# A change to a kernel

A Trainium2 kernel in raw Bass. Each change is traced through the code before it is run; then its result is given, and at the end why.

## The inputs

The reference program's inputs, by name, type and shape:

~~~text
x: float32 [8, 512, 256]
ctx_768: float32 [8, 64, 192]
L0_xattn_ln1_w: float32 [256]
L0_xattn_ln1_b: float32 [256]
L0_xattn_ln2_w: float32 [192]
L0_xattn_ln2_b: float32 [192]
L0_xattn_ln3_w: float32 [256]
L0_xattn_ln3_b: float32 [256]
L0_xattn_Wq: float32 [256, 256]
L0_xattn_Wkv: float32 [192, 512]
L0_xattn_Wproj: float32 [256, 256]
L0_xattn_bproj: float32 [256]
L0_xattn_W1: float32 [256, 1024]
L0_xattn_b1: float32 [1024]
L0_xattn_W2: float32 [1024, 256]
L0_xattn_b2: float32 [256]
L1_xattn_Wq1: float32 [256, 1024]
L1_xattn_Wk1: float32 [256, 1024]
L1_xattn_Wv1: float32 [256, 1024]
L1_xattn_Wo1: float32 [1024, 256]
L1_xattn_bo1: float32 [256]
L1_xattn_Wq2: float32 [256, 1024]
L1_xattn_Wk2: float32 [192, 1024]
L1_xattn_Wv2: float32 [192, 1024]
L1_xattn_Wo2: float32 [1024, 256]
L1_xattn_bo2: float32 [256]
L1_xattn_Wp: float32 [256, 2048]
L1_xattn_bp: float32 [2048]
L1_xattn_Wf: float32 [1024, 256]
L1_xattn_bf: float32 [256]
L1_xattn_g1: float32 [256]
L1_xattn_b1: float32 [256]
L1_xattn_g2: float32 [256]
L1_xattn_b2: float32 [256]
L1_xattn_g3: float32 [256]
L1_xattn_b3: float32 [256]
~~~

## The kernel

This version passes the check below. Parts that the changes do not touch are left out, as marked.

~~~python
import numpy as np
import concourse.bass as bass
from concourse import mybir
from concourse.alu_op_type import AluOpType as ALU
from contextlib import ExitStack
from dataclasses import dataclass
FP = mybir.dt.float32
FR = mybir.dt.float32r
ACT = mybir.ActivationFunctionType
AX = mybir.AxisListType
NB, NT, C, CC, NK, FF = 8, 512, 256, 192, 64, 1024
EPS = 1e-5
P_LN1W, P_LN1B, P_LN2W, P_LN2B, P_LN3W, P_LN3B = 0, 2, 4, 6, 8, 10
# ... lines 14 to 20 stand in the diff
    j = np.arange(512)[None, :]
# ... lines 22 to 28 left out
        self.sem, self.base, self.step = sem, base, step
    def __call__(self, i):
        return self.base + self.step * (i + 1)
class Steps(Event):
# ... lines 33 to 35 left out
    def next(self):
        self.n += 1
        return self.n - 1
# ... lines 39 to 41 left out
    def wait_ge(self, event, i):
        value = event(i)
        if i < 0 or self.passed.get(event.sem.name, 0) >= value:
            return
        self.passed[event.sem.name] = value
        self.eng.wait_ge(event.sem, value)
# ... lines 48 to 65 left out
class Area:
    def __init__(self, a, size, base=0):
        self.a, self.size, self.at = a, size, base
    def take(self, *dims):
        off = self.at
        self.at += int(np.prod(dims))
        assert self.at <= self.size, (self.at, self.size)
        return shaped(self.a, off, dims)
    def pair(self, *dims):
        return self.take(*dims), self.take(*dims)
# ... lines 76 to 79 left out
def build(nc, x, ctx_in, par, con, bias, wts, out):
    es = ExitStack()
    with es:
        R = es.enter_context(nc.sbuf_tensor("R", [128, NR], FR))
        F = es.enter_context(nc.sbuf_tensor("F", [128, NF], FP))
        PS = es.enter_context(nc.psum_tensor("PS", [128, 4096], FP))
        xs = nc.dram_tensor("xs", [NB, NT, C], FP, kind="Internal").ap()
# ... lines 87 to 100 left out
        pool, sp = Engine(nc.gpsimd), Engine(nc.sync)
# ... lines 102 to 120 left out
        ra, fa = Area(R, NR), Area(F, NF)
        ident, prm = fa.take(128), fa.take(NPAR)
        ve, rstd, mhalf = fa.take(4), fa.take(4), fa.take(4)
# ... lines 124 to 129 stand in the diff
        slot = [ra.take(4096) for _ in range(4)]
        par_in, const_in, bias_in = event("par_in", 2, 16), event("const_in", 3, 16), event("bias_in", 5, 16)
        x_in = [event(f"x_in{i}", 0, 16) for i in range(5)]
        x_out = [event(f"x_out{i}", 0, 16) for i in range(5)]
# ... lines 134 to 139 left out
        ln_tr, ln_aff = event("ln_tr", 41), event("ln_aff", 82)
        ln_nh, ln_nl = event("ln_nh", 40), event("ln_nl", 40)
        ln_nh.base = ln_nl.base = -1
        x_bias = event("x_bias", 40)
# ... lines 144 to 168 stand in the diff
        def ln_stats(k, src, n):
            dve.wait_ge(par_in, 1)
            for q in range(4):
                m = nc.vector.bn_stats(stt[:, q, :], src[:, q, 0:n])
            m.then_inc(dve_step.sem, 1)
            dve.wait_ge(dve_step, dve_step.next())
            for q in range(4):
                m = nc.vector.bn_aggr(mv[:, q, :], stt[:, q, :])
            m.then_inc(dve_step.sem, 1)
# ... lines 178 to 185 stand in the diff
            nc.gpsimd.tensor_tensor(rstd, ve, mhalf, ALU.pow).then_inc(ln_rstd.sem, 1)
        def ln_scale(k, src, n):
            dve.wait_ge(ln_rstd, k)
            dve.wait_ge(ln_nl, k - 1)
            for q in range(4):
                m = nc.vector.tensor_scalar(xt[:, q, 0:n], src[:, q, 0:n], mv[:, q, 0:1], rstd[:, q:q + 1],
# ... lines 192 to 198 stand in the diff
                                    ).then_inc(x_bias.sem, 1)
        def ln_transpose(k, b0):
            pe.wait_ge(ln_unit, k)
            transposes(bank(b0), xt, 0)
            transposes(bank(b0 + 1), xt, 1).then_inc(ln_tr.sem, 1)
        def ln_affine(k, wcol, bcol, b0):
            act.wait_ge(ln_tr, k)
            for h in range(2):
                act_copy(xf[:, h, :], bank(b0 + h), scale=prm[:, wcol + h:wcol + h + 1],
                         bias=prm[:, bcol + h:bcol + h + 1]).then_inc(ln_aff.sem, 1)
        def ln_split_dve(k, b):
            dve.wait_ge(ln_aff, 2 * k + 1)
            nc.vector.tensor_copy(ns[b % 2][0], xf).then_inc(ln_nh.sem, 1)
            dve.wait_ge(ln_nh, k)
            dve_rest(ns[b % 2][1], xf, ns[b % 2][0]).then_inc(ln_nl.sem, 1)
        def ln_split_pool(k, to):
            pool.wait_ge(ln_aff, 2 * k + 1)
            pool_copy(to[0], xf).then_inc(ln_nh.sem, 1)
            pool.wait_ge(ln_nh, k)
            pool_rest(to[1], xf, to[0]).then_inc(ln_nl.sem, 1)
        def place(key):
            at = {"w1": 1, "w2": 2, "q1": 0, "k1": 3, "v1": 1, "o1": 2, "q2": 0, "k2": 3, "v2": 1, "o2": 2}
# ... lines 221 to 247 left out
        def wait_weights(queue, *keys):
            for job in every:
                if job.key in keys:
                    queue.wait_ge(w_lo_pool if job.by_pool else w_lo_dve, job.rest)
        def sp_weight(jobs, i):
            if i >= len(jobs):
                return
            before = [j for j in jobs[:i] if j.port == jobs[i].port]
            if before:
                sp.wait_ge(w_lo_pool if before[-1].by_pool else w_lo_dve, before[-1].rest)
            nc.sync.dma_start(jobs[i].stage, jobs[i].src).then_inc(w_in[jobs[i].port].sem, 16)
        def dve_weight(job):
            dve.wait_ge(w_in[job.port], job.load)
            nc.vector.tensor_copy(job.hi, job.stage).then_inc(w_hi.sem, 1)
            dve_weight_rest(job)
        def act_weight(job):
            act.wait_ge(w_in[job.port], job.load)
            act_copy(job.hi, job.stage).then_inc(w_hi.sem, 1)
        def dve_weight_rest(job):
            if not job.by_pool:
                dve.wait_ge(w_hi, job.number)
                dve_rest(job.lo, job.stage, job.hi).then_inc(w_lo_dve.sem, 1)
        def pool_weight(job):
            if job.by_pool:
                pool.wait_ge(w_hi, job.number)
                pool_rest(job.lo, job.stage, job.hi).then_inc(w_lo_pool.sem, 1)
        def ok(v, n):
            return 0 <= v < n
        with nc.sbuf_tensor("R1", [128, 20992], FR) as r, nc.sbuf_tensor("F1", [128, NALL - 20992], FP) as g:
            ra, fa = Area(r, 20992), Area(g, NALL - 20992)
# ... lines 278 to 286 left out
            SQ1, SR1 = [fa.take(32) for _ in range(2)], [fa.take(32) for _ in range(2)]
            M1 = fa.take(4, 128)
            OF1, SF1, RS1 = [fa.take(NT) for _ in range(2)], fa.take(NT), fa.take(NT)
            q1_s, k1_s, v1_s = [[ra.pair(*d) for _ in range(3)] for d in ((NT,), (512,), (4, 128))]
            nm1 = ra.take(NT)
            P1 = ra.pair(4, NT)
            yn = P1[0][:, 0:2, :], P1[0][:, 2:4, :]
            o1_s = [(slot[3][:, 1024 * i:1024 * i + 512], slot[3][:, 1024 * i + 512:1024 * i + 1024]) for i in range(4)]
# ... lines 295 to 304 stand in the diff
            pst3 = [wk[:, 1024 * i:1024 * i + 1024] for i in range(2)]
            OA, OB = wk[:, 2048:2560], wk[:, 2560:3072]
# ... lines 307 to 324 stand in the diff
            ra, fa = Area(r, 22528), Area(g, NALL - 22528)
            kt5, vb5 = [ra.pair(NT) for _ in range(2)], [ra.pair(8, 128) for _ in range(2)]
            gs5, vs5 = [ra.take(8, 512) for _ in range(2)], [ra.take(8, 512) for _ in range(2)]
            stage5 = fa.take(8 * 512)
            cT = ns[1]
        XB = [X1, X0, X0, X4]
        g0 = jobs_of(("k2", "q2", "v2", "o2"), stage5)
        g1 = jobs_of(("kv", "q", "proj"), stage1)
        g2 = jobs_of(("w1", "w2"), w12_stage)
        g3 = jobs_of(("q1", "k1", "v1"), pst1[1])
        g4 = jobs_of(("o1",), wk[:, 2048:3072])
        g5 = jobs_of(("p", "f"), w4_stage, 1)
# ... lines 337 to 347 left out
        def sp_products():
# ... lines 349 to 354 left out
            for p in range(8):
                sp.wait_ge(g5_lo, 2 * p + 1)
                nc.sync.dma_start(gd[:, :, p, :].rearrange("b p w -> p b w"), f32(gs5[p % 2])).then_inc(g5_out[p % 2].sem, 16)
                sp.wait_ge(vw5_lo, 4 * p + 3)
# ... lines 359 to 651 left out
        def act_attention0():
            act.wait_ge(ln_tr, 0)
            for k, n in ((0, 128), (1, 64)):
                act_copy(xf[0:n, k, :], bank(k)[0:n, :], scale=prm[0:n, P_LN2W + k:P_LN2W + k + 1],
                         bias=prm[0:n, P_LN2B + k:P_LN2B + k + 1]).then_inc(ln_aff.sem, 1)
# ... lines 657 to 705 left out
        def dve_attention0():
# ... lines 707 to 737 left out
            for s in loop0:
# ... lines 739 to 783 left out
                if ok(e, N0) and e % 2 == 1:
                    b = e // 2
                    for half in range(2):
                        xv = X1[b % 4][:, 2 * half:2 * half + 2, :]
# ... lines 788 to 929 left out
        def act_mlp():
            for n in range(NM + 2):
                b, m_ = divmod(n, 8)
                if n < NM:
                    act.wait_ge(up_mm, n)
                    act.wait_ge(h_lo, n - 3)
                    nc.scalar.activation(mlp0_hf[n % 3], bank(n % 4), ACT.Gelu,
                                         bias=prm[:, P_FB1 + m_:P_FB1 + m_ + 1]).then_inc(gelu.sem, 1)
# ... lines 938 to 942 left out
        def dve_mlp():
            for n in range(NM + 2):
# ... lines 945 to 952 left out
                if n >= 2 and (n - 2) % 8 == 7:
# ... lines 954 to 956 left out
                    for i in range(2):
                        xv = X0[b2 % 2][:, 2 * i:2 * i + 2, :]
# ... lines 959 to 994 left out
        def after_mlp(queue):
            queue.wait_ge(down_mm, NM - 1)
            queue.wait_ge(gelu, NM - 1)
            queue.wait_ge(w_lo_dve, [j.rest for j in g3 if not j.by_pool][-1])
            queue.wait_ge(w_lo_pool, [j.rest for j in g3 if j.by_pool][-1])
            queue.wait_ge(h_lo, NM - 1)
            for b in (6, 7):
                queue.wait_ge(x_out[b % 2], store_no[1, b])
        N3 = 8 * NB
# ... lines 1004 to 1011 left out
        v3_mm, v3_hi, v3_lo = event("v_mm", N3), event("v_hi", N3), event("v_lo", N3)
        b3_mm, b3_max = event("b_mm", 4 * N3), event("b_max", 4 * N3)
        nm3_mm, nm3_neg = event("nm_mm", N3), event("nm_neg", N3)
        c3_mm, e3 = event("c_mm", 4 * N3), event("exp", 4 * N3)
        p3_hi, p3_lo = event("p_hi", 4 * N3), event("p_lo", 4 * N3)
        d3_mm, d3_sum, d3_out = event("d_mm", 4 * N3), event("d_sum", N3), event("d_out", N3)
        rec3, mul3, o3_hi, o3_lo = event("rec", N3), event("o_mul", N3), event("o_hi", N3), event("o_lo", N3)
        o3_mm, o3_add = event("o_mm", N3), event("x_add", N3)
# ... lines 1020 to 1025 left out
        def sp_values(b):
# ... lines 1027 to 1037 stand in the diff
                for j in range(4):
                    if ok(d - 1, N3) and j == 0:
                        k, i = (d - 1) % 2, (d - 1) // 2
                        sp.wait_ge(rec3, d - 1)
                        nc.sync.dma_start(sd[k][0:1024].rearrange("(p k) -> p k", k=8), SR3[k]).then_inc(out3[k].sem, 16)
                        sp.wait_ge(out3[k], i)
                        sp.wait_ge(mul3, d - 2)
                        for h in range(2):
                            nc.sync.dma_start(RS3[64 * h:64 * h + 64, :], sd[k][512 * h:512 * h + 512]
                                              .partition_broadcast(64)).then_inc(in3[k].sem, 16)
                    if ok(d, N3) and j == 3:
                        sp.wait_ge(d3_sum, d)
                        sp.wait_ge(rec3, d - 2)
# ... lines 1051 to 1053 left out
                    if j == 1 and ok(e, N3) and e % 8 == 7:
                        sp_store(2, e // 8, xs, o3_add, e)
                    if s == 0:
                        sp_weight(g4, 2 * j + 2)
# ... lines 1058 to 1073 stand in the diff
                kk = slice(128 * j, 128 * j + 128)
                if part == 0:
# ... lines 1076 to 1080 left out
                    pe.wait_ge(e3, 4 * t + j - 1)
                    for h in range(2):
                        nc.tensor.matmul(bank(h), ka[i][h][:, kk], qa[i][h], start=True, stop=False)
                else:
                    pe.wait_ge(nm3_neg, t)
# ... lines 1086 to 1088 left out
            def project(u, n):
# ... lines 1090 to 1093 left out
                if n == 0:
                    pe.wait_ge(o3_add, last_o3(u - 4))
# ... lines 1096 to 1099 left out
            def project_v(u):
                b, p = divmod(u - u % 2, 8)
                wait_weights(pe, "v1")
                pe.wait_ge(nm3_neg, u - 1)
# ... lines 1104 to 1108 left out
                m.then_inc(v3_mm.sem, 1)
# ... lines 1110 to 1118 left out
            def values(d, j):
# ... lines 1120 to 1128 left out
                m.then_inc(d3_mm.sem, 1)
            def output(e, half, bk):
                pe.wait_ge(o3_lo, e)
                wait_weights(pe, "o1")
                for q in (2 * half, 2 * half + 1):
                    o = bank(bk)[:, 256 * (q % 2):256 * (q % 2) + 256]
                    for i in range(2):
# ... lines 1136 to 1145 stand in the diff
                    if ok(u, N3) and j == 0:
# ... lines 1147 to 1157 left out
                    if ok(u, N3) and j >= 2:
                        if j == 2:
                            pe.wait_ge(v3_lo, u)
                            pe.wait_ge(o3_add, last_o3(s - 3) + 1)
                            pe.wait_ge(b3_max, 4 * u - 1)
                        else:
                            pe.wait_ge(b3_max, 4 * u + 1)
                            if norm:
                                pe.wait_ge(ln_aff, 2 * (18 + b) + 1)
# ... lines 1167 to 1170 left out
                    if j % 2 == 1 and ok(e, N3) and e % 2 == 1:
                        if j == 3:
                            pe.wait_ge(b3_max, min(4 * u + 2, 4 * N3 - 1))
                            pe.wait_ge(o3_add, e - 3)
                            output(e, 0, 2)
# ... lines 1176 to 1185 stand in the diff
                        transposes(bank(6), M3, 0).then_inc(nm3_mm.sem, 1)
                    if ok(u, N3) and j in (1, 2):
# ... lines 1188 to 1200 stand in the diff
                act.wait_ge(qk_mm, 2 * u + n)
                if n == 0:
                    act.wait_ge(c3_mm, 4 * (u - 2) + 3)
                    for h in range(2):
                        act_copy(qa[i][h][top, :], src[64 * h:64 * h + 64, :])
                        act_copy(qa[i][h][low, :], src[64 * h:64 * h + 64, :]).then_inc(q3_hi.sem, 1)
                else:
                    for h in range(2):
                        act_copy(ka[i][h][top, :], src[64 * h:64 * h + 64, :]).then_inc(k3_hi.sem, 1)
            def exponent(t, j):
                n = 4 * t + j
# ... lines 1212 to 1217 stand in the diff
                for j in range(4):
# ... lines 1219 to 1224 left out
                    if ok(u, N3) and j == 1:
                        g = u // 2
                        act.wait_ge(v3_mm, u)
                        act.wait_ge(d3_mm, 4 * (2 * g - 3) + 3)
                        act.wait_ge(v3_set, 0)
                        src = bank(6).rearrange("p (t a e) -> p t a e", t=2, a=2)
# ... lines 1231 to 1234 left out
                    if ok(d, N3) and j == 3:
                        act.wait_ge(d3_mm, 4 * d + 3)
# ... lines 1237 to 1243 left out
                    if ok(u, N3) and j == 3:
                        act.wait_ge(nm3_mm, u)
                        act.wait_ge(c3_mm, 4 * (u - 2) + 3)
                        act.wait_ge(k3_clear, u % 2)
# ... lines 1248 to 1257 stand in the diff
                for h in range(2):
                    hs = src[64 * h:64 * h + 64, :]
# ... lines 1260 to 1280 left out
            def largest(u, q, b0):
                dve.wait_ge(b3_mm, 4 * u + q)
                dve.wait_ge(nm3_mm, u - 1)
# ... lines 1284 to 1293 stand in the diff
                    if ok(d - 1, N3) and j == 0:
# ... lines 1295 to 1304 left out
                    if ok(u, N3) and j == 1:
                        s_ = v3_s[(u // 2) % 2]
                        src = bank(6).rearrange("p (t a e) -> p t a e", t=2, a=2)
# ... lines 1308 to 1318 left out
                    if j % 2 == 1 and ok(e, N3) and e % 2 == 1:
                        half = int(j == 1)
                        xv = X0[e // 8 % 2][:, 2 * half:2 * half + 2, :]
                        dve.wait_ge(o3_mm, e - 1 + half)
                        dve.wait_ge(x_bias, 16 + e // 8)
                        if e % 8 > 1:
                            dve.wait_ge(o3_add, e - 3 + half)
                        nc.vector.tensor_tensor(xv, bank(7 if half else 2).rearrange("p (a c) -> p a c", a=2), xv, ALU.add
                                                ).then_inc(o3_add.sem, 1)
                    if ok(u, N3) and j in (1, 2):
                        largest(u, 2 * j - 2, 2)
# ... lines 1330 to 1352 stand in the diff
                            pool.wait_ge(k3_hi, 2 * u + h)
# ... lines 1354 to 1364 left out
                    if ok(t, N3):
                        pool.wait_ge(e3, 4 * t + j)
                        pool.wait_ge(d3_mm, 4 * (t - 1) + j)
                        pool_copy(P3[0][:, j, :], pst3[j % 2]).then_inc(p3_hi.sem, 1)
# ... lines 1369 to 1387 stand in the diff
            queue.wait_ge(ln_unit, 25)
            queue.wait_ge(x_bias, 24)
            queue.wait_ge(o3_add, N3 - 1)
            for b in (6, 7):
                queue.wait_ge(x_out[b % 2], store_no[2, b])
        N4, LAG = 4 * NB, 8
        loop4 = range(N4 + LAG + 1)
        sc_mm, sc_max, sc_sub = event("sc_mm", N4), event("sc_max", N4), event("sc_sub", N4)
        e4, s4, rec4, p4_mul = event("exp", N4), event("sum", N4), event("rec", N4), event("p_mul", N4)
        t4_mm, t4_hi, t4_lo = event("t_mm", 2 * N4), event("t_hi", 2 * N4), event("t_lo", 2 * N4)
        o4_mm, o4_add = event("o_mm", N4), event("x_add", N4)
        up4_mm, gelu4, gate4 = event("up_mm", NM), event("gelu", NM), event("gate", NM)
        h4_hi, h4_lo, down4_mm = event("h_hi", NM), event("h_lo", NM), event("down_mm", NM)
# ... lines 1401 to 1425 stand in the diff
                if i % 4 == 2 and 0 < b < NB - 1:
                    sp.wait_ge(o4_mm, 4 * b - 1)
# ... lines 1428 to 1435 stand in the diff
                pe.wait_ge(t4_lo, 2 * c + half - 1)
                for k in range(4):
                    pr = 4 * half + k
                    m = nc.tensor.transpose(bank(2)[:, 128 * k:128 * k + 128], E4[c % 3][:, 128 * pr:128 * pr + 128], ident)
                m.then_inc(t4_mm.sem, 1)
            def scores(c):
                b, q = divmod(c, 4)
# ... lines 1443 to 1449 stand in the diff
                    for k in range(2):
                        m = mm3(o, [v[:, k, 128 * q:128 * q + 128] for v in ns[b % 2]],
# ... lines 1452 to 1462 left out
            def up(n):
                b, m_ = divmod(n, 8)
                pe.wait_ge(ln_nl, number4["g", b])
# ... lines 1466 to 1473 left out
            def down(n):
                b, m_ = divmod(n, 8)
                pe.wait_ge(h4_lo, n)
# ... lines 1477 to 1482 stand in the diff
                            m_ == 0 and q % 2 == 0, m_ == 7, share=True)
# ... lines 1484 to 1489 stand in the diff
                    scores(i)
                if ok(c, N4):
# ... lines 1492 to 1495 left out
                    down(n - 1)
# ... lines 1497 to 1508 stand in the diff
                act.wait_ge(o4_mm, c - 1)
                act_copy(flat(PT[0][:, 4 * half:4 * half + 4, :]), bank(2)).then_inc(t4_hi.sem, 1)
            def gelus(n):
# ... lines 1512 to 1540 stand in the diff
            def turned(c, half):
                dve.wait_ge(t4_hi, 2 * c + half)
                dve_rest(flat(PT[1][:, 4 * half:4 * half + 4, :]), bank(2), flat(PT[0][:, 4 * half:4 * half + 4, :])
                         ).then_inc(t4_lo.sem, 1)
            def sums(c):
                dve.wait_ge(e4, c)
                nc.vector.tensor_reduce(sm4, heads(E4[c % 3]), AX.X, ALU.add).then_inc(s4.sem, 1)
                dve.wait_ge(s4, c)
                dve.wait_ge(p4_mul, c - 2)
                nc.vector.reciprocal(rc4[c % 2], sm4).then_inc(rec4.sem, 1)
# ... lines 1551 to 1557 stand in the diff
            def gates(n):
# ... lines 1559 to 1563 left out
            def rests(n):
                dve.wait_ge(h4_hi, n)
# ... lines 1566 to 1571 stand in the diff
                    rests(n - 1)
                if ok(i - 1, N4):
                    sums(i - 1)
                if ok(i, N4):
# ... lines 1576 to 1581 stand in the diff
                if ok(n, NM):
                    gates(n)
                    rests(n)
                if n >= 8 and n % 8 == 0:
                    b = n // 8 - 1
                    dve.wait_ge(down4_mm, n - 1)
                    dve.wait_ge(x_bias, number4["g", b] - 1)
                    for k in range(2):
                        xv = X4[b % 5][:, 2 * k:2 * k + 2, :]
                        nc.vector.tensor_tensor(xv, bank(6 + k).rearrange("p (a c) -> p a c", a=2), xv, ALU.add
                                                ).then_inc(res4.sem, 1)
                if ok(c, N4):
                    b, q = divmod(c, 4)
                    dve.wait_ge(o4_mm, c)
                    dve.wait_ge(x_bias, number4["x", b] - 1)
                    nc.vector.tensor_tensor(X4[b % 5][:, q, :], bank(3)[:, 0:256], X4[b % 5][:, q, :], ALU.add
# ... lines 1598 to 1600 left out
# ... lines 1601 to 1610 stand in the diff
                pool.wait_ge(down4_mm, n - 2)
# ... lines 1612 to 1617 stand in the diff
                    nc.gpsimd.tensor_tensor(ev, ev, rc4[(i - 1) % 2].unsqueeze(2).to_broadcast([128, 16, 64]), ALU.mult
# ... lines 1619 to 1627 stand in the diff
                    kind, b, k = norm4[i]
                    pool.wait_ge(ln_unit, k)
                    pool.wait_ge(bias_in, 4)
                    xv = X4[b % 5]
                    nc.gpsimd.tensor_tensor(xv, xv, (brow if kind == "x" else brow4).unsqueeze(1).to_broadcast([128, 4, C]),
                                            ALU.add).then_inc(x_bias.sem, 1)
                if ok(n + 1, NM):
                    rounds(n + 1)
                if i in norm4:
                    if kind == "x":
                        pool.wait_ge(sc_mm, 4 * (b - 2) + 3)
                        ln_split_pool(k, ns[b % 2])
# ... lines 1640 to 1645 stand in the diff
            sp_products()
            after_products(sp)
# ... lines 1648 to 1655 stand in the diff
            after_products(pe)
# ... lines 1657 to 1664 stand in the diff
            after_products(act)
# ... lines 1666 to 1673 stand in the diff
            after_products(dve)
# ... lines 1675 to 1682 stand in the diff
            after_products(pool)
# ... lines 1684 to 1691 stand in the diff
# ... lines 1692 to 1718 left out
~~~

## The check

Each version is built for the chip and then run in the instruction-level simulator with its race detector on. The run must end, and the outputs must be finite and agree with the reference within bounds. A version can fail by a data race, a semaphore race, a deadlock, NaN or inf, wrong values, a read of memory that it has not written, or a refusal by the build. The simulator fills memory that was never written with NaN and refuses most reads of bytes that still belong to an earlier tile.

## Change 1, to the kernel above

~~~diff
--- before.py
+++ after.py
@@ -14,7 +14,7 @@
 P_G1, P_B1, P_G2, P_B2, P_G3, P_B3 = 12, 14, 16, 18, 20, 22
 P_FB1, P_FBP, NPAR = 24, 32, 48
 K_ID, K_M1, K_M2, K_S1, NCON = 0, 128, 640, 896, 1408
-NR, NF, NALL = 20480, 3552, 29128
+NR, NF, NALL = 20480, 3616, 29064
 def constants():
     c = np.zeros((128, NCON), np.float32)
     p = np.arange(128)[:, None]
@@ -124,6 +124,7 @@
         stt, mv = fa.take(4, 6), fa.take(4, 2)
         X0 = [fa.take(4, C) for _ in range(2)]
         brow = fa.take(C)
+        mx4, sm4, rc4 = fa.take(16), fa.take(16), [fa.take(16) for _ in range(2)]
         xt = fa.take(4, C)
         xf = xt.rearrange("p a b -> p (a b)").rearrange("p (a b) -> p a b", a=2)
         ns = [ra.pair(2, NT) for _ in range(2)]
@@ -144,25 +145,28 @@
         w_hi, w_lo_dve, w_lo_pool = event("w_hi", 0), event("w_lo_dve", 0), event("w_lo_pool", 0)
         def view(t, b):
             return t[b].rearrange("(p q) c -> p q c", p=128)
-        BUFS = (4, 2, 2, 5)
+        BUFS = ((0, 1, 2, 3), (0, 1), (0, 1), (0, 2, 3, 4, 1))
         load_no, store_no = {}, {}
+        def x_at(st, b):
+            return BUFS[st][b % len(BUFS[st])]
         n_load, n_store = [0, 1, 0, 0, 0], [0] * 5
         for st in range(4):
             for b in range(NB):
-                i = b % BUFS[st]
+                i = x_at(st, b)
                 load_no[st, b], store_no[st, b] = n_load[i], n_store[i]
                 n_load[i] += 1
                 n_store[i] += 1
+        def xbuf(st, b):
+            return XB[st][b % len(BUFS[st])]
         def sp_load(st, b, src):
-            i = b % BUFS[st]
+            i = x_at(st, b)
             sp.wait_ge(x_out[i], store_no[st, b] - 1)
             if st:
-                sp.wait_ge(x_out[b % BUFS[st - 1]], store_no[st - 1, b])
-            nc.sync.dma_start(XB[st][i], view(src, b)).then_inc(x_in[i].sem, 16)
+                sp.wait_ge(x_out[x_at(st - 1, b)], store_no[st - 1, b])
+            nc.sync.dma_start(xbuf(st, b), view(src, b)).then_inc(x_in[i].sem, 16)
         def sp_store(st, b, dst, added, n):
-            i = b % BUFS[st]
             sp.wait_ge(added, n)
-            nc.sync.dma_start(view(dst, b), XB[st][i]).then_inc(x_out[i].sem, 16)
+            nc.sync.dma_start(view(dst, b), xbuf(st, b)).then_inc(x_out[x_at(st, b)].sem, 16)
         def sp_bias(i):
             sp.wait_ge(x_bias, 8 * i - 1)
             nc.sync.dma_start(brow, bias[i].partition_broadcast(128)).then_inc(bias_in.sem, 16)
@@ -178,8 +182,8 @@
             dve.wait_ge(dve_step, dve_step.next())
             nc.vector.tensor_scalar(ve, mv[:, :, 1], EPS, None, ALU.add).then_inc(ln_var.sem, 1)
         def ln_x_stats(st, b):
-            dve.wait_ge(x_in[b % BUFS[st]], load_no[st, b])
-            ln_stats(1 + 8 * st + b, XB[st][b % BUFS[st]], C)
+            dve.wait_ge(x_in[x_at(st, b)], load_no[st, b])
+            ln_stats(1 + 8 * st + b, xbuf(st, b), C)
         def ln_pool_rstd(k):
             pool.wait_ge(ln_var, k)
             pool.wait_ge(mhalf_set, 0)
@@ -192,7 +196,7 @@
                                             ALU.subtract, ALU.mult)
             m.then_inc(ln_unit.sem, 1)
         def ln_add(queue, st, b):
-            xv = XB[st][b % BUFS[st]]
+            xv = xbuf(st, b)
             queue.wait_ge(ln_unit, 1 + 8 * st + b)
             queue.wait_ge(bias_in, st)
             queue.eng.tensor_tensor(xv, xv, brow.unsqueeze(1).to_broadcast([128, 4, C]), ALU.add
@@ -295,10 +299,11 @@
             w12_stage = fa.take(512)
             mlp0_hf = [pst1[0][:, 0:512], pst1[0][:, 512:1024], flat(m1f)]
             mlp0_hs = [(yd_all[:, 1024 * i:1024 * i + 512], yd_all[:, 1024 * i + 512:1024 * i + 1024]) for i in range(4)]
-        with nc.sbuf_tensor("R3", [128, 24700], FR) as r, nc.sbuf_tensor("F3", [128, NALL - 24700], FP) as g:
-            ra, fa = Area(r, 24700), Area(g, NALL - 24700)
+        with nc.sbuf_tensor("R3", [128, 24576], FR) as r, nc.sbuf_tensor("F3", [128, NALL - 24576], FP) as g:
+            ra, fa = Area(r, 24576), Area(g, NALL - 24576)
             ka, kb, qa, qb = [[[ra.take(NT) for _ in range(2)] for _ in range(2)] for _ in range(4)]
             v3_s = [ra.pair(4, 2, 192) for _ in range(2)]
+            p3_at = ra.at
             P3 = ra.pair(4, 2 * NT)
             o3_s = [ra.pair(NT) for _ in range(2)]
             wk = fa.take(6 * 512)
@@ -307,18 +312,19 @@
             RS3 = fa.take(NT)
             M3 = fa.take(4, 128)
             SQ3, SR3 = [fa.take(8) for _ in range(2)], [fa.take(8) for _ in range(2)]
-        with nc.sbuf_tensor("R4", [128, 20480], FR) as r, nc.sbuf_tensor("F4", [128, NALL - 20480], FP) as g:
-            ra, fa = Area(r, 20480), Area(g, NALL - 20480)
+        with (nc.sbuf_tensor("R4", [128, p3_at], FR) as r, nc.sbuf_tensor("F4", [128, 6144], FP) as g,
+              nc.sbuf_tensor("R5", [128, 6144], FR) as r2, nc.sbuf_tensor("F5", [128, NALL - p3_at - 12288], FP) as g2):
+            ra, fa = Area(r, p3_at), Area(g, 6144)
             p_w, f_w = ra.pair(2, 2 * FF), ra.pair(8, C)
+            h4 = [ra.pair(NT) for _ in range(2)]
+            E4, X4_own = [fa.take(1024) for _ in range(3)], [fa.take(4, C) for _ in range(3)]
+            X4 = [X0[0], *X4_own, X0[1]]
+            ra, fa = Area(r2, 6144), Area(g2, NALL - p3_at - 12288)
+            PT = ra.pair(8, 128)
             ns4 = [ra.pair(2, NT) for _ in range(2)]
-            PT = ra.pair(8, 128)
-            h4 = [ra.pair(NT) for _ in range(2)]
-            X4 = X0 + [fa.take(4, C) for _ in range(3)]
-            E4 = [fa.take(1024) for _ in range(3)]
             w4_stage = fa.take(2048)
             hf4, gf4 = [[w4_stage[:, 1024 * i + 512 * k:1024 * i + 512 * k + 512] for k in range(2)] for i in range(2)]
             brow4 = fa.take(C)
-            mx4, sm4, rc4 = fa.take(16), fa.take(16), [fa.take(16) for _ in range(2)]
             g_b = [shaped(slot[i], 0, (8, 2, 2, 128)) for i in (0, 3)]
             vw_b = [shaped(slot[i], 0, (8, 2, 256)) for i in (1, 2)]
         with nc.sbuf_tensor("R0", [128, 22528], FR) as r, nc.sbuf_tensor("F0", [128, NALL - 22528], FP) as g:
@@ -1027,11 +1033,15 @@
             nc.sync.dma_start(f32(slot[(1, 2)[b % 2]]), vd[b].rearrange("p a w -> p (a w)")).then_inc(v_in[b % 2].sem, 16)
         def tail3(s, j):
             return 4 * (s - (N3 - 1)) + j - 1
+        early4 = (4, 6)
+        def after3(b):
+            return (2, b + 1) if b + 1 < NB else (3, 0)
         def last_o3(e):
             return 2 * ((e - 1) // 2)
         def sp_attention1():
             sp_weight(g4, 0)
             sp_weight(g4, 1)
+            ahead = sp_attention2()
             for s in loop3:
                 d = s - 1
                 b, p = divmod(max(s, 0), 8)
@@ -1058,16 +1068,18 @@
                         sp_weight(g4, 2 * j + 3)
                     at = tail3(s, j)
                     if at == 0:
-                        sp_bias(3)
-                        sp_load(3, 0, xs)
-                    if at == 2:
                         sp.wait_ge(qk_mm, 2 * N3 - 1)
                         sp_keys(0)
-                    if at == 4:
                         sp.wait_ge(v3_mm, N3 - 1)
                         sp_values(0)
-                if s >= 0 and b + 1 < NB and p == 3:
-                    sp_load(2, b + 1, xs)
+                    if at in early4:
+                        next(ahead)
+                if ok(s, N3) and p == 3:
+                    if b + 1 == NB:
+                        sp_bias(3)
+                    sp_load(*after3(b), xs)
+            for _ in ahead:
+                pass
         def pe_attention1():
             def scores(t, j, part):
                 i = t % 2
@@ -1136,10 +1148,11 @@
                         m = mm3(o, [v[:, 128 * q:128 * q + 128] for v in o3_s[i]],
                                 [v[:, e % 8 - 1 + i, :] for v in W3o], i == 0, i == 1)
                 m.then_inc(o3_mm.sem, 1)
+            ahead = pe_attention2()
             for s in loop3:
                 t, u, d = s, s + 1, s - 1
                 b, p = divmod(max(t, 0), 8)
-                norm = t >= 0 and b + 1 < NB and p == 6
+                norm = ok(t, N3) and p == 6
                 for j in range(4):
                     if ok(t, N3):
                         scores(t, j, 0)
@@ -1176,10 +1189,6 @@
                         else:
                             pe.wait_ge(b3_max, min(4 * u - 1, 4 * N3 - 1))
                             pe.wait_ge(o3_add, e - 2)
-                            if tail3(s, j) > 8:
-                                pe.wait_ge(ln_aff, 2 * 25 + 1)
-                            elif tail3(s, j) > 0:
-                                pe.wait_ge(ln_aff, 2 * 24 + 1)
                             output(e, 1, 7)
                     if ok(u, N3) and j == 3:
                         pe.wait_ge(b3_max, 4 * u + 3)
@@ -1188,13 +1197,13 @@
                         if j == 2:
                             pe.wait_ge(b3_max, 4 * u)
                         largest(u, 2 * j - 2, 2)
-                    if tail3(s, j) == 8:
-                        pe.wait_ge(nm3_neg, N3 - 1)
-                        pe.wait_ge(o3_add, N3 - 3)
-                        ln_transpose(25, 6)
+                    if tail3(s, j) in early4:
+                        next(ahead)
                     if j == 2 and norm:
                         pe.wait_ge(b3_max, 4 * u + 1)
                         ln_transpose(18 + b, 6)
+            for _ in ahead:
+                pass
         def act_attention1():
             def project(u, n):
                 i, src = u % 2, bank(2 + n)
@@ -1212,6 +1221,7 @@
                 act.wait_ge(c3_mm, n)
                 act.wait_ge(p3_lo, n - 2)
                 nc.scalar.activation(pst3[n % 2], bank(0, 2), ACT.Exp, scale=0.125).then_inc(e3.sem, 1)
+            ahead = act_attention2()
             for s in loop3:
                 t, u, d = s, s + 1, s - 1
                 b, p = divmod(max(t, 0), 8)
@@ -1248,10 +1258,12 @@
                         for h in range(2):
                             m = act_copy(qb[u % 2][h][64:65, :], bank(6)[64 * h:64 * h + 1, :], scale=-1.0)
                         m.then_inc(nm3_neg.sem, 1)
-                    if tail3(s, j) == 8:
-                        ln_affine(25, P_G2, P_B2, 6)
-                    if j == 2 and t >= 0 and b + 1 < NB and p == 6:
-                        ln_affine(18 + b, P_G1, P_B1, 6)
+                    if tail3(s, j) in early4:
+                        next(ahead)
+                    if j == 2 and ok(t, N3) and p == 6:
+                        ln_affine(18 + b, *((P_G1, P_B1) if b + 1 < NB else (P_G2, P_B2)), 6)
+            for _ in ahead:
+                pass
         def dve_attention1():
             def project(u, n):
                 i, src = u % 2, bank(2 + n)
@@ -1284,10 +1296,11 @@
                 dve.wait_ge(m3_set, 0)
                 nc.vector.tensor_reduce(M3[:, q, 0:128:64], bank(b0, 2).rearrange("p (a b) -> p a b", a=2),
                                         AX.X, ALU.max).then_inc(b3_max.sem, 1)
+            ahead = dve_attention2()
             for s in loop3:
                 t, u, d = s, s + 1, s - 1
                 b, p = divmod(max(t, 0), 8)
-                more = t >= 0 and b + 1 < NB
+                more = ok(t, N3)
                 for j in range(4):
                     if ok(u, N3) and j == 0:
                         project(u, 0)
@@ -1330,23 +1343,25 @@
                     if s == 0:
                         for job in g4[2 * j:2 * j + 2]:
                             dve_weight(job)
-                    if tail3(s, j) == 5:
-                        ln_x_stats(3, 0)
-                        ln_scale(25, X0[0], C)
+                    if tail3(s, j) in early4:
+                        next(ahead)
                     if more and j == 0 and p == 4:
-                        ln_x_stats(2, b + 1)
+                        ln_x_stats(*after3(b))
                 if more and p == 4:
                     ln_scale(18 + b, X0[(b + 1) % 2], C)
+            for _ in ahead:
+                pass
         def pool_attention1():
             nc.gpsimd.memset(M3, 0.0).then_inc(m3_set.sem, 1)
             for i in range(2):
                 nc.gpsimd.memset(f32(v3_s[i][0][:, :, :, 64:128]), 1.0)
                 m = nc.gpsimd.memset(f32(v3_s[i][1][:, :, :, 64:128]), 0.0)
             m.then_inc(v3_set.sem, 1)
+            ahead = pool_attention2()
             for s in loop3:
                 t, u, d = s, s + 1, s - 1
                 b, p = divmod(max(t, 0), 8)
-                more = t >= 0 and b + 1 < NB
+                more = ok(t, N3)
                 for j in range(4):
                     if ok(u, N3) and j == 0:
                         for h in range(2):
@@ -1369,19 +1384,17 @@
                     if s == 0:
                         for job in g4[2 * j:2 * j + 2]:
                             pool_weight(job)
-                    if tail3(s, j) == 5:
-                        ln_pool_rstd(25)
-                        ln_add(pool, 3, 0)
-                    if tail3(s, j) == 8:
-                        pool.wait_ge(v3_mm, 55)
-                        ln_split_pool(25, ns[0])
+                    if tail3(s, j) in early4:
+                        next(ahead)
                     if j == 2 and more and p == 6:
                         pool.wait_ge(v3_mm, 8 * (b - 1) + 7)
                         ln_split_pool(18 + b, ns[(b + 1) % 2])
                     if more and j == 0 and p == 4:
                         ln_pool_rstd(18 + b)
                 if more and p == 4:
-                    ln_add(pool, 2, b + 1)
+                    ln_add(pool, *after3(b))
+            for _ in ahead:
+                pass
         def after_attention1(queue):
             queue.wait_ge(ln_nl, 25)
             queue.wait_ge(ln_aff, 51)
@@ -1401,25 +1414,33 @@
         res4 = event("res", 2 * NB)
         norm4, number4 = {}, {("x", 0): 25}
         for i in loop4:
-            kind = "x" if i % 4 == 1 else "g" if i % 4 == 3 and i >= 7 else None
+            kind = "x" if i % 4 == 1 and i > 1 or i == 2 else "g" if i % 4 == 3 and i >= 7 else None
             b = i // 4 + 1 if kind == "x" else (i - 7) // 4
             if kind and b < NB:
                 norm4[i] = kind, b, 25 + len(number4)
                 number4[kind, b] = 25 + len(number4)
+        def norm_bank(i):
+            return 6 if i < LAG else 0
+        def weights_at(i):
+            return g5[2 * i - 4:2 * i - 2] if 2 <= i < 10 else []
         def sp_attention2():
-            nc.sync.dma_start(brow4, bias[4].partition_broadcast(128)).then_inc(bias_in.sem, 16)
+            sp.wait_ge(d3_mm, 4 * N3 - 1)
             sp_load(3, 1, xs)
-            for i in range(4):
-                sp_weight(g5, i)
             sp_keys(1)
-            sp_values(1)
             for i in loop4:
                 b = i // 4
-                if i % 4 == 1 and b + 2 < NB:
+                if i == 2:
+                    after_attention1(sp)
+                    nc.sync.dma_start(brow4, bias[4].partition_broadcast(128)).then_inc(bias_in.sem, 16)
+                    for k in range(4):
+                        sp_weight(g5, k)
+                    sp_values(1)
+                    sp_load(3, 2, xs)
+                if i % 4 == 1 and 0 < b < NB - 2:
                     sp_load(3, b + 2, xs)
-                if i < 8:
-                    sp_weight(g5, 2 * i + 4)
-                    sp_weight(g5, 2 * i + 5)
+                if 2 <= i < 8:
+                    for k in range(2 * i, 2 * i + 2):
+                        sp_weight(g5, k)
                 if i % 4 == 0 and 0 < b < NB - 1:
                     sp.wait_ge(sc_mm, i - 1)
                     sp_keys(b + 1)
@@ -1428,8 +1449,9 @@
                     sp_values(b + 1)
                 if i % 4 == 0 and i >= LAG + 4:
                     sp_store(3, (i - LAG - 4) // 4, out, res4, 2 * ((i - LAG - 4) // 4) + 1)
+                yield i
             for b in range(3, NB):
-                sp.wait_ge(x_out[b % 5], store_no[3, b])
+                sp.wait_ge(x_out[x_at(3, b)], store_no[3, b])
         def pe_attention2():
             def turn(c, half):
                 pe.wait_ge(p4_mul, c)
@@ -1443,7 +1465,9 @@
                 pe.wait_ge(ln_nl, number4["x", b])
                 pe.wait_ge(g_in[b % 2], b // 2)
                 pe.wait_ge(sc_sub, c - 1)
-                if c - 1 in norm4:
+                if c == 0:
+                    pe.wait_ge(e3, 4 * N3 - 1)
+                if c - 1 in norm4 and c - 1 >= LAG:
                     pe.wait_ge(ln_aff, 2 * norm4[c - 1][2] + 1)
                 for half in range(2):
                     o = bank(half).rearrange("p (a s) -> p a s", a=4)
@@ -1477,6 +1501,7 @@
                 wait_weights(pe, "f")
                 if m_ == 0:
                     pe.wait_ge(res4, 2 * b - 1)
+                    pe.wait_ge(ln_aff, 2 * number4["g", 0] + 1)
                 for q in range(4):
                     o = bank(6 + q // 2)[:, 256 * (q % 2):256 * (q % 2) + 256]
                     m = mm3(o, [v[:, 128 * q:128 * q + 128] for v in h4[n % 2]], [v[:, m_, :] for v in f_w],
@@ -1484,6 +1509,8 @@
                 m.then_inc(down4_mm.sem, 1)
             for i in loop4:
                 c, n = i - 2, 2 * (i - LAG)
+                if i == 2:
+                    after_attention1(pe)
                 if ok(c, N4):
                     turn(c, 0)
                 if ok(i, N4):
@@ -1497,12 +1524,14 @@
                 if ok(c, N4):
                     output(c)
                 if i in norm4:
-                    pe.wait_ge(sc_sub, min(i, N4 - 1))
-                    ln_transpose(norm4[i][2], 0)
+                    if i >= LAG:
+                        pe.wait_ge(sc_sub, min(i, N4 - 1))
+                    ln_transpose(norm4[i][2], norm_bank(i))
                 if ok(n + 1, NM):
                     up(n + 1)
                 if ok(n, NM):
                     down(n)
+                yield i
         def act_attention2():
             def turned(c, half):
                 act.wait_ge(t4_mm, 2 * c + half)
@@ -1512,29 +1541,29 @@
                 m_ = n % 8
                 act.wait_ge(up4_mm, n)
                 act.wait_ge(gate4, n - 2)
-                if n < 2:
-                    act.wait_ge(w_lo_pool, g5[-1].rest)
+                act.wait_ge(w_lo_pool, g5[-1].rest)
                 nc.scalar.activation(gf4[n % 2], bank(5), ACT.Gelu, bias=prm[:, P_FBP + 8 + m_:P_FBP + 9 + m_]
                                      ).then_inc(gelu4.sem, 1)
             for i in loop4:
                 c, n = i - 2, 2 * (i - LAG)
+                if i == 2:
+                    after_attention1(act)
                 if ok(c, N4):
                     turned(c, 0)
+                    turned(c, 1)
                 if ok(i, N4):
                     act.wait_ge(sc_sub, i)
                     nc.scalar.activation(E4[i % 3], E4[i % 3], ACT.Exp, scale=0.125).then_inc(e4.sem, 1)
-                if ok(c, N4):
-                    turned(c, 1)
-                if i < 8:
-                    for job in g5[2 * i:2 * i + 2]:
-                        act_weight(job)
+                for job in weights_at(i):
+                    act_weight(job)
                 if ok(n, NM):
                     gelus(n)
                 if i in norm4:
                     kind, _, k = norm4[i]
-                    ln_affine(k, *((P_G2, P_B2) if kind == "x" else (P_G3, P_B3)), 0)
+                    ln_affine(k, *((P_G2, P_B2) if kind == "x" else (P_G3, P_B3)), norm_bank(i))
                 if ok(n + 1, NM):
                     gelus(n + 1)
+                yield i
         def dve_attention2():
             def heads(v):
                 return v.rearrange("p (h s) -> p h s", h=16)
@@ -1551,7 +1580,10 @@
             def largest(c):
                 dve.wait_ge(sc_mm, c)
                 nc.vector.tensor_reduce(mx4, heads(bank(0, 2)), AX.X, ALU.max).then_inc(sc_max.sem, 1)
+            def differences(c):
                 dve.wait_ge(sc_max, c)
+                if c == 0:
+                    dve.wait_ge(d3_mm, 4 * N3 - 1)
                 dve.wait_ge(t4_mm, 2 * (c - 3) + 1)
                 nc.vector.tensor_tensor(heads(E4[c % 3]), heads(bank(0, 2)), mx4.unsqueeze(2).to_broadcast([128, 16, 64]),
                                         ALU.subtract).then_inc(sc_sub.sem, 1)
@@ -1566,6 +1598,8 @@
                 dve_rest(h4[n % 2][1], hf4[n % 2], h4[n % 2][0]).then_inc(h4_lo.sem, 1)
             for i in loop4:
                 c, n = i - 2, 2 * (i - LAG)
+                if i == 2:
+                    after_attention1(dve)
                 if ok(c, N4):
                     turned(c, 0)
                 if ok(n - 1, NM):
@@ -1576,6 +1610,8 @@
                     largest(i)
                 if ok(c, N4):
                     turned(c, 1)
+                if ok(i, N4):
+                    differences(i)
                 if i in norm4:
                     kind, b, k = norm4[i]
                     ln_scale(k, X4[b % 5], C)
@@ -1601,10 +1637,11 @@
                 if i + 1 in norm4:
                     kind, b, k = norm4[i + 1]
                     if kind == "x":
-                        dve.wait_ge(x_in[b % 5], load_no[3, b])
+                        dve.wait_ge(x_in[x_at(3, b)], load_no[3, b])
                     else:
                         dve.wait_ge(o4_add, 4 * b + 3)
                     ln_stats(k, X4[b % 5], C)
+                yield i
         def pool_attention2():
             def rounds(n):
                 pool.wait_ge(gate4, n)
@@ -1612,6 +1649,8 @@
                 pool_copy(h4[n % 2][0], hf4[n % 2]).then_inc(h4_hi.sem, 1)
             for i in loop4:
                 n = 2 * (i - LAG)
+                if i == 2:
+                    after_attention1(pool)
                 if ok(i - 1, N4):
                     pool.wait_ge(rec4, i - 1)
                     ev = E4[(i - 1) % 3].rearrange("p (h s) -> p h s", h=16)
@@ -1619,9 +1658,8 @@
                                             ).then_inc(p4_mul.sem, 1)
                 if i in norm4:
                     ln_pool_rstd(norm4[i][2])
-                if i < 8:
-                    for job in g5[2 * i:2 * i + 2]:
-                        pool_weight(job)
+                for job in weights_at(i):
+                    pool_weight(job)
                 if ok(n, NM):
                     rounds(n)
                 if i in norm4:
@@ -1640,6 +1678,7 @@
                     else:
                         pool.wait_ge(up4_mm, 8 * (b - 2) + 7)
                         ln_split_pool(k, ns4[b % 2])
+                yield i
         block = es.enter_context(nc.Block())
         @block.sync
         def _(e):
@@ -1648,8 +1687,6 @@
             sp_attention0()
             after_mlp(sp)
             sp_attention1()
-            after_attention1(sp)
-            sp_attention2()
         @block.tensor
         def _(e):
             pe_products()
@@ -1657,8 +1694,6 @@
             pe_attention0()
             after_mlp(pe)
             pe_attention1()
-            after_attention1(pe)
-            pe_attention2()
         @block.scalar
         def _(e):
             act_products()
@@ -1666,8 +1701,6 @@
             act_attention0()
             after_mlp(act)
             act_attention1()
-            after_attention1(act)
-            act_attention2()
         @block.vector
         def _(e):
             dve_products()
@@ -1675,8 +1708,6 @@
             dve_attention0()
             after_mlp(dve)
             dve_attention1()
-            after_attention1(dve)
-            dve_attention2()
         @block.gpsimd
         def _(e):
             pool_products()
@@ -1684,8 +1715,6 @@
             pool_attention0()
             after_mlp(pool)
             pool_attention1()
-            after_attention1(pool)
-            pool_attention2()
 _W = {"kv": "L0_xattn_Wkv", "q": "L0_xattn_Wq", "proj": "L0_xattn_Wproj", "w1": "L0_xattn_W1",
       "w2": "L0_xattn_W2", "q1": "L1_xattn_Wq1", "k1": "L1_xattn_Wk1", "v1": "L1_xattn_Wv1",
       "o1": "L1_xattn_Wo1", "q2": "L1_xattn_Wq2", "k2": "L1_xattn_Wk2", "v2": "L1_xattn_Wv2",
~~~

### Trace

1. The diff, in order.
- Constants: NF +64, NALL −64; `mx4, sm4, rc4` move into the permanent F area.
- `BUFS` becomes index tuples, with `x_at` and `xbuf`; `x_in`/`x_out` indices follow.
- R3 is trimmed to 24576. Region 4 is split into R4/F4/R5/F5; `E4` and `X4_own` now lie over `P3`.
- Attention 1: the norm of (3,0) joins the regular p==3/4/6 slots. Each engine gets an `ahead` generator, stepped at tail 4 and 6 and drained after the loop.
- Attention 2: the functions become generators, with `after_attention1` at i==2. The norm of x 1 moves to i=2, banks 6/7 serve norms below LAG, and weights start at i=2. `largest` is split in two, and both ACT `turned` calls come before the exp.
- The blocks lose their separate attention 2 calls.

2. Space. R3: ka, kb, qa, qb take 8192 and v3_s 6144, so p3_at = 14336. P3 takes 8192 and o3_s 2048, total 24576: exact. R4: 8192+4096+2048 = 14336: exact. F4: 3072+3072 = 6144: exact. R5: 2048+4096 = 6144: exact. F5 has 29064−14336−12288 = 2440 and needs 2048+256 = 2304. NF grows by exactly the 64 columns of mx4, sm4 and the two rc4. The F1 contents are partly left out, so its 64-column loss cannot be closed.

3. Buffer rotation. Stage 3 uses X4 = [X0[0], own0, own1, own2, X0[1]] with indices 0,2,3,4,1. (3,4) lands in X0[1], index 1, and waits for the store of (2,7) through `store_no[st, b] - 1`. (3,0) takes X0[0] after the store of (2,6). The last load, (3,7), is issued at i=21 and needs the store of (3,2), issued at i=20. This closes.

4. Norm 25. `sp_load(3,0)` is at s=59; stats and scale are at s=60, the transpose at s=62. The pool's split waits `v3_mm` 55 before overwriting ns[0]. PE waits `ln_aff` 51 at u=63, j=3 before bank 6 takes the M3 transposes. `sp_bias(3)` waits x_bias 23, the last use of the old brow. Closed.

5. Tail positions: N3 = 64, tail 4 is s=64, j=1 and tail 6 is s=64, j=3. At s=64, d=63, so P3 is still read by values(63, j). Can E4 or X4_own overwrite P3? `differences(0)` has `dve.wait_ge(d3_mm, 4 * N3 - 1)`, and `sp_attention2` waits the same before loading (3,1). E4[1] follows on the same DVE queue with that wait passed. Banks 0/1 are guarded by `pe.wait_ge(e3, 4 * N3 - 1)`. Closed.

6. Can that wait hang? DVE and ACT stand at i=0 until values(63,3), which PE issues in s=64. PE's scores(0) needs ln_nl 25, keys 0 and e3 255, all earlier. At i=1 scores(1) needs sc_sub(0), which follows d3_mm 255. No cycle in the printed lines; the place of values within j is left out.

7. Attention 2 from i=2. ACT does turned(c,0), turned(c,1), then exp. DVE does turned(c,0), sums, largest, turned(c,1), differences. PE's second turn waits t4_lo of the first; nothing before it needs sc_sub(i). Norms at i=2, 5, 7 use banks 6/7, and down waits ln_aff of g 0. Slot 2 (o1) is reloaded only after o3_add 63. SP feeds jobs 4,5 at i=2 after 0–3, and consumers take 0,1 at i=2. With 512-column jobs, p and f make 12 jobs, finished at i=7, before gelus(0) at i=8. Closed as far as `jobs_of` can be inferred.

8. Semaphores stepped early. Two events carry one name: `rec3 ... = event("rec", N3)` and `rec4 ... = event("rec", N4)`. Is it one semaphore? The definition of `event` is left out. But Event holds `sem, base, step`, a value is `self.base + self.step * (i + 1)`, and `passed` is keyed by `event.sem.name`. Each creation passes a count, and names such as "exp", "gelu", "x_add", "rec" repeat over phases. A base and a count are what consecutive phases on one semaphore need: rec3 covers base+1 to base+64 and rec4 starts at base+65.

9. Trips over "rec". DVE's block `if ok(d - 1, N3) and j == 0` handles d−1=62 at s=64, j=0 and d−1=63 only at s=65, j=0. Its body is left out, but SP's matching block waits `rec3, d - 1` at the same trip. rec3(63) cannot come sooner than s=64, j=3 anyway: it needs d3_sum(63), which follows d3_mm 255, and then the sums carried by SP at j==3. Between these, at s=64, j=3, DVE runs `next(ahead)` for i=1, which calls `sums(0)`: `nc.vector.reciprocal(rc4[c % 2], sm4).then_inc(rec4.sem, 1)`.

So, counted from the base: 63 after rec3(62); 64 after rec4(0), which is the value of rec3(63); 65 after rec3(63), which is the value of rec4(0). The order of the two phases is swapped.

10. Consequence. At s=65, j=0 SP executes `sp.wait_ge(rec3, d - 1)` with d−1=63, target 64. rec4(0) already meets it. SP then issues `nc.sync.dma_start(sd[k][0:1024]..., SR3[k])` with k=1, while the DVE reciprocal that fills SR3[1] for d=63 comes later and is unordered with the read. The printed waits after it (`out3`, `mul3` 62) come after the DMA and do not help. The Trainium skill's overview says engines synchronise only through semaphores, so nothing else orders them.

11. Does the pool hang instead? At i=1 it waits rec4(0), target 65, which arrives with rec3(63). DVE's remaining i=1 work is largest(1), differences(1) and ln_stats(26); none needs the pool. The pool is delayed, not locked, by the printed lines.

12. Other shared names: "exp" is safe, since e3 255 precedes e4(0). "x_add" and "o_mm" are first used by attention 2 at i=2, after o3_add 63. sc_*, "sum" and "p_mul" have no attention 1 twin printed. Only "rec" is swapped.

13. Weighing. Memory overlay, banks and rotation close. The early sums(0) shifts the "rec" count, so SP reads SR3[1] before its writer is ordered: an unordered DMA read against a DVE write. The doubt is whether `event` shares semaphores by name. If it does, a data race is the forecast, with a semaphore-race report second.

Verdict before the run: it fails with a data race (chance of passing: 35 in 100).

### Result

The version failed with a data race.

~~~text
RaceCondition: Single-core race (core 0)
WRITE(F3) without proper synchronization with prior op READ(F3) that updates rec_out1 to 640, but this WRITE only waited on rec_out1 >= 624. The prior op is SDMA packets on HWDGE queue of SP (qSPDynamicHW) engines 0,1,2,3,4,5,6,7,8,9,10,11,12,13,14,15 (#506 on engine 0).
Prior Instruction I-998 :  SP DMACopy wait:S[rec]>=80 out=[dt.float32@sd_set+4096:[[8, 128], [1, 8]]] in=[dt.float32@F3_set+4120:[[4488, 128], [1, 8]]] queue=qSPDynamicHW mode=Copy oob_is_err=True cce_op=AluOpType.bypass single_packet=False ant_dge_precooked=True  update:S[rec_out1]+=16
Current Instruction I-21874 : DVE Reciprocal wait:S[rec_out1]>=624 out=[dt.float32@F3_set+4120:[[4488, 128], [1, 8]]] in=[dt.float32@F3_set+4104:[[4488, 128], [1, 8]]]  update:S[rec]++1
~~~

## Trying a fix

Steps 8 to 10 found it. Message: `S[rec]>=80` is a base of 16 plus 64, the value of rec3(63), which rec4(0) supplies early. I-998 therefore reads `SR3[1]` and takes rec_out1 to 640 before I-21874, which waited only for 624, rewrites it. `rec4` needs its own count.

~~~diff
--- before.py
+++ after.py
@@ -1407,5 +1407,5 @@
         loop4 = range(N4 + LAG + 1)
         sc_mm, sc_max, sc_sub = event("sc_mm", N4), event("sc_max", N4), event("sc_sub", N4)
-        e4, s4, rec4, p4_mul = event("exp", N4), event("sum", N4), event("rec", N4), event("p_mul", N4)
+        e4, s4, rec4, p4_mul = event("exp", N4), event("sum", N4), event("rec4", N4), event("p_mul", N4)
         t4_mm, t4_hi, t4_lo = event("t_mm", 2 * N4), event("t_hi", 2 * N4), event("t_lo", 2 * N4)
         o4_mm, o4_add = event("o_mm", N4), event("x_add", N4)
~~~

With its own name, `rec4` no longer raises the count that SP reads for rec3(63), so the DMA waits for the reciprocal of d=63. The pool's wait for rec4(0) is now met by that instruction alone. "exp" keeps its order through d3_mm 255; "o_mm" and "x_add" start after o3_add 63. One more semaphore is taken, likely within the budget. The main risk is a later fault in the overlaid regions that this race hid. Chance of passing: 77 in 100.

The patched version deadlocked.

~~~text
DeadlockException: Deadlock detected!
simulate(): machine quiescent with 49 timeline(s) still parked — deadlock:
  core 0 I-1050: parked on SemWait { wait: SyncWait { sync_type: semaphore, id: 187, ant_name: Some("o_mm"), wait_mode: sem_ge_imm, wait_value: Some(88), wait_reg: None }, receive_overhead_ns: 0 }
  core 0 I-11734: parked on DeviceAcquire { device: Engine { engine: PE, component: WAIT_STAGE }, role: OTHER, parts: DeviceParts { mask: 65535, mode: 0 } }
  core 0 I-11734: parked on SemWait { wait: SyncWait { sync_type: semaphore, id: 213, ant_name: Some("gate"), wait_mode: sem_ge_imm, wait_value: Some(1), wait_reg: None }, receive_overhead_ns: 29 }
  core 0 I-11735: parked on DeviceAcquire { device: Engine { engine: PE, component: WAIT_STAGE }, role: OTHER, parts: DeviceParts { mask: 65535, mode: 0 } }
[cut]
~~~

### A second try, on top of the first

The race is gone; a deadlock it hid now shows. In the printed part of the cut message, PE waits "gate" for 1, likely up(1) on gate4(0), and SP waits "o_mm" for 88, which fits o4_mm(7) at i=10. DVE's gates(0) needs gelu4(0), and ACT's gelus(0) at i=8 waits `g5[-1].rest`. SP feeds jobs 0 to 15, so `g5` likely has 16, not the 12 of step 7. `weights_at` moved their work two trips later, so jobs 14 and 15 fall at i=9. ACT waits for them at i=8, while the pool stands in rounds(0) on gate4(0). That closes the circle. The wait itself is needed, since `gf4` lies over `w4_stage`. All jobs must therefore be taken by i=8, ahead of gelus(0) and rounds(0).

~~~diff
--- before.py
+++ after.py
@@ -1423,5 +1423,5 @@
             return 6 if i < LAG else 0
         def weights_at(i):
-            return g5[2 * i - 4:2 * i - 2] if 2 <= i < 10 else []
+            return g5[2 * i - 4:2 * i - 2 if i < LAG else None] if 2 <= i <= LAG else []
         def sp_attention2():
             sp.wait_ge(d3_mm, 4 * N3 - 1)
~~~

At i=8 the slice becomes `g5[12:]`, so ACT and the pool both finish jobs 12 to 15 before gelus(0) and rounds(0). SP issues those loads at i=6 and i=7, and their stage reuse waits only on jobs 8 to 11, taken by i=7. No memory moves and no count changes. With only 12 jobs the patch would do nothing. The remaining risk is a fault in later trips, which neither run is shown to have reached. Chance of passing: 80 in 100.

The patched version passed the check.

The pass bears out both edits together; the patched version was not run on a chip. It cures both faults, the second by inference: that `g5` has more than 14 jobs was read into the left-out `jobs_of`, and "up(1) on gate4(0)" into left-out lines of `up`. The start at s=64 stays. The price is one more semaphore and jobs 12 to 15 bunched at i=8. The second edit was not run alone.

## Why change 1 failed

A wait for at least a count cannot tell whose increment reached it. Where two phases share a counting semaphore, an increment that a wait did not count must therefore be ordered after that wait or after the increments that the wait counted; here the increment of `rec4` for c=0 came after neither. Before the change, attention 2 began only after the whole of attention 1, so every increment of `rec3` came before the first of `rec4`.

The second rule is that a wait must not stand, in an in-order queue, ahead of work on that same queue which the wait needs. The earlier kernel handled `g5[2 * i:2 * i + 2]` for i below 8, so the jobs were done before `gelus(0)` at i=8. The change moved those slices two trips later and left the wait for `g5[-1].rest` where it was.

A chip would be harmed by the first fault too: the wait really passes, and the DMA can fetch old reciprocals.

The trace in hindsight. Steps 8 to 10 decided it and hold: shared "rec", swapped order, early SP read of SR3[1]. The message names S[rec] only on two instructions of attention 1: the DMA that waits for 80, and the left-out DVE reciprocal at d−1=63, which does write SR3[1]. That attention 2 counts on it too, step 8's doubt, is borne out by the first try: the rename of `rec4` alone, and the race was no longer reported.

Step 7 rested on a guess, "p and f make 12 jobs", since `jobs_of` is left out. The failing version's `weights_at` covers 8 trips, which is room for 16 jobs, and SP's calls reach job 15. The deadlock of the first try and the pass of the patched version bear out a count above 14. With 12 jobs the second edit would have changed nothing.

Step 7's 12 jobs, "finished at i=7, before gelus(0) at i=8", are therefore false, and they left a second fault unnamed, hidden by the race until the first try removed it. Step 12's list rests on printed names alone; the pass reported no further fault.

To carry over. When a later phase is started inside the tail of an earlier one, list the semaphores the two share by name, and check for each wait on them that no increment of the other phase can stand in for one it counts; it is enough that the earlier phase's last increment still precedes the later phase's first. When work is moved to later trips, recheck each wait for its last item against the trip at which that item is now handled.
